# One-hot matmul lookup for eight 1000-row tables, and selection matmuls in place of the split-embedding transposes

A Trainium2 kernel in raw Bass, reviewed for correctness before it was run.

## The reference

~~~python
import numpy as np
import jax
import jax.numpy as jnp
def _softmax(x, axis=-1):
    return jax.nn.softmax(x, axis=axis)
def _gelu(x):
    return jax.nn.gelu(x, approximate=True)
def _silu(x):
    return jax.nn.silu(x)
def _sigmoid(x):
    return jax.nn.sigmoid(x)
def _layernorm(x, axis=-1, eps=1e-05):
    m = jnp.mean(x, axis=axis, keepdims=True)
    v = jnp.var(x, axis=axis, keepdims=True)
    return (x - m) / jnp.sqrt(v + eps)
def _scatter_add(tgt, idx, src, axis=0):
    return tgt.at[idx].add(src)
def _segment_sum(src, seg, n):
    return jax.ops.segment_sum(src, seg, n)
kernel_name = 'mk_dlrm_tower_d1_rec_r8_d5c9ba'
def setup_inputs(seed: int=0):
    np.random.seed(seed)
    _w = jnp.asarray
    def _rec_inputs():
        import jax
        import jax.numpy as jnp
        _tk = jax.random.key(seed)
        dense_ctx = jax.random.normal(jax.random.fold_in(_tk, 190), (512, 16), jnp.float32)
        ids = jnp.stack([jax.random.randint(jax.random.fold_in(_tk, 200 + f), (512,), 0, v, jnp.int32) for f, v in enumerate([1250, 1250, 12500, 12500, 1250, 1000, 12500, 125000, 1250, 125000, 1000, 1000, 1000, 1000, 12500, 1000, 125000, 12500, 12500, 1000, 125000, 1250, 125000, 1000, 1250, 12500, 1000, 1250, 125000, 12500, 12500, 1250, 1000, 1250, 1250, 12500, 1000, 1250, 12500, 1000])], axis=1)
        tbl_0 = 0.05 * jax.random.normal(jax.random.fold_in(_tk, 500 + 0), (1250, 32), jnp.float32)
        tbl_1 = 0.05 * jax.random.normal(jax.random.fold_in(_tk, 500 + 1), (1250, 32), jnp.float32)
        tbl_2 = 0.05 * jax.random.normal(jax.random.fold_in(_tk, 500 + 2), (12500, 32), jnp.float32)
        tbl_3 = 0.05 * jax.random.normal(jax.random.fold_in(_tk, 500 + 3), (12500, 32), jnp.float32)
        tbl_4 = 0.05 * jax.random.normal(jax.random.fold_in(_tk, 500 + 4), (1250, 32), jnp.float32)
        tbl_5 = 0.05 * jax.random.normal(jax.random.fold_in(_tk, 500 + 5), (1000, 32), jnp.float32)
        tbl_6 = 0.05 * jax.random.normal(jax.random.fold_in(_tk, 500 + 6), (12500, 32), jnp.float32)
        tbl_7 = 0.05 * jax.random.normal(jax.random.fold_in(_tk, 500 + 7), (125000, 32), jnp.float32)
        tbl_8 = 0.05 * jax.random.normal(jax.random.fold_in(_tk, 500 + 8), (1250, 32), jnp.float32)
        tbl_9 = 0.05 * jax.random.normal(jax.random.fold_in(_tk, 500 + 9), (125000, 32), jnp.float32)
        tbl_10 = 0.05 * jax.random.normal(jax.random.fold_in(_tk, 500 + 10), (1000, 32), jnp.float32)
        tbl_11 = 0.05 * jax.random.normal(jax.random.fold_in(_tk, 500 + 11), (1000, 32), jnp.float32)
        tbl_12 = 0.05 * jax.random.normal(jax.random.fold_in(_tk, 500 + 12), (1000, 32), jnp.float32)
        tbl_13 = 0.05 * jax.random.normal(jax.random.fold_in(_tk, 500 + 13), (1000, 32), jnp.float32)
        tbl_14 = 0.05 * jax.random.normal(jax.random.fold_in(_tk, 500 + 14), (12500, 32), jnp.float32)
        tbl_15 = 0.05 * jax.random.normal(jax.random.fold_in(_tk, 500 + 15), (1000, 32), jnp.float32)
        tbl_16 = 0.05 * jax.random.normal(jax.random.fold_in(_tk, 500 + 16), (125000, 32), jnp.float32)
        tbl_17 = 0.05 * jax.random.normal(jax.random.fold_in(_tk, 500 + 17), (12500, 32), jnp.float32)
        tbl_18 = 0.05 * jax.random.normal(jax.random.fold_in(_tk, 500 + 18), (12500, 32), jnp.float32)
        tbl_19 = 0.05 * jax.random.normal(jax.random.fold_in(_tk, 500 + 19), (1000, 32), jnp.float32)
        tbl_20 = 0.05 * jax.random.normal(jax.random.fold_in(_tk, 500 + 20), (125000, 32), jnp.float32)
        tbl_21 = 0.05 * jax.random.normal(jax.random.fold_in(_tk, 500 + 21), (1250, 32), jnp.float32)
        tbl_22 = 0.05 * jax.random.normal(jax.random.fold_in(_tk, 500 + 22), (125000, 32), jnp.float32)
        tbl_23 = 0.05 * jax.random.normal(jax.random.fold_in(_tk, 500 + 23), (1000, 32), jnp.float32)
        tbl_24 = 0.05 * jax.random.normal(jax.random.fold_in(_tk, 500 + 24), (1250, 32), jnp.float32)
        tbl_25 = 0.05 * jax.random.normal(jax.random.fold_in(_tk, 500 + 25), (12500, 32), jnp.float32)
        tbl_26 = 0.05 * jax.random.normal(jax.random.fold_in(_tk, 500 + 26), (1000, 32), jnp.float32)
        tbl_27 = 0.05 * jax.random.normal(jax.random.fold_in(_tk, 500 + 27), (1250, 32), jnp.float32)
        tbl_28 = 0.05 * jax.random.normal(jax.random.fold_in(_tk, 500 + 28), (125000, 32), jnp.float32)
        tbl_29 = 0.05 * jax.random.normal(jax.random.fold_in(_tk, 500 + 29), (12500, 32), jnp.float32)
        tbl_30 = 0.05 * jax.random.normal(jax.random.fold_in(_tk, 500 + 30), (12500, 32), jnp.float32)
        tbl_31 = 0.05 * jax.random.normal(jax.random.fold_in(_tk, 500 + 31), (1250, 32), jnp.float32)
        tbl_32 = 0.05 * jax.random.normal(jax.random.fold_in(_tk, 500 + 32), (1000, 32), jnp.float32)
        tbl_33 = 0.05 * jax.random.normal(jax.random.fold_in(_tk, 500 + 33), (1250, 32), jnp.float32)
        tbl_34 = 0.05 * jax.random.normal(jax.random.fold_in(_tk, 500 + 34), (1250, 32), jnp.float32)
        tbl_35 = 0.05 * jax.random.normal(jax.random.fold_in(_tk, 500 + 35), (12500, 32), jnp.float32)
        tbl_36 = 0.05 * jax.random.normal(jax.random.fold_in(_tk, 500 + 36), (1000, 32), jnp.float32)
        tbl_37 = 0.05 * jax.random.normal(jax.random.fold_in(_tk, 500 + 37), (1250, 32), jnp.float32)
        tbl_38 = 0.05 * jax.random.normal(jax.random.fold_in(_tk, 500 + 38), (12500, 32), jnp.float32)
        tbl_39 = 0.05 * jax.random.normal(jax.random.fold_in(_tk, 500 + 39), (1000, 32), jnp.float32)
        _rk = jax.random.fold_in(_tk, 7)
        W_top1 = 0.0354441 * jax.random.normal(jax.random.fold_in(_tk, 801), (796, 512), jnp.float32)
        W_top2 = 0.0441942 * jax.random.normal(jax.random.fold_in(_tk, 802), (512, 256), jnp.float32)
        W_top3 = 0.0625 * jax.random.normal(jax.random.fold_in(_tk, 803), (256, 1), jnp.float32)
        b_top1 = jnp.zeros((512,), jnp.float32)
        b_top2 = jnp.zeros((256,), jnp.float32)
        return (dense_ctx, ids, tbl_0, tbl_1, tbl_2, tbl_3, tbl_4, tbl_5, tbl_6, tbl_7, tbl_8, tbl_9, tbl_10, tbl_11, tbl_12, tbl_13, tbl_14, tbl_15, tbl_16, tbl_17, tbl_18, tbl_19, tbl_20, tbl_21, tbl_22, tbl_23, tbl_24, tbl_25, tbl_26, tbl_27, tbl_28, tbl_29, tbl_30, tbl_31, tbl_32, tbl_33, tbl_34, tbl_35, tbl_36, tbl_37, tbl_38, tbl_39, W_top1, b_top1, W_top2, b_top2, W_top3)
    dense_ctx, ids, tbl_0, tbl_1, tbl_2, tbl_3, tbl_4, tbl_5, tbl_6, tbl_7, tbl_8, tbl_9, tbl_10, tbl_11, tbl_12, tbl_13, tbl_14, tbl_15, tbl_16, tbl_17, tbl_18, tbl_19, tbl_20, tbl_21, tbl_22, tbl_23, tbl_24, tbl_25, tbl_26, tbl_27, tbl_28, tbl_29, tbl_30, tbl_31, tbl_32, tbl_33, tbl_34, tbl_35, tbl_36, tbl_37, tbl_38, tbl_39, W_top1, b_top1, W_top2, b_top2, W_top3 = _rec_inputs()
    def _L0_rec_setup():
        import jax, jax.numpy as jnp
        import numpy as np
        NUM_FIELDS = 40
        EMBED_DIM = 32
        BATCH = 512
        NUM_PAIRS = NUM_FIELDS * (NUM_FIELDS - 1) // 2
        key = jax.random.key(seed)
        k1, k2 = jax.random.split(key)
        inputs = jax.random.normal(k1, (BATCH, NUM_FIELDS, EMBED_DIM), dtype=jnp.float32)
        std = (2.0 / (EMBED_DIM + EMBED_DIM)) ** 0.5
        bilinear_matrices = jax.random.normal(k2, (NUM_PAIRS, EMBED_DIM, EMBED_DIM), dtype=jnp.float32) * std
        return {'inputs': inputs, 'bilinear_matrices': bilinear_matrices}
    _L0_rec_all = _L0_rec_setup()
    _L0_rec_in = {k: v for k, v in _L0_rec_all.items() if k in ('bilinear_matrices',)}
    del _L0_rec_all
    return {'dense_ctx': dense_ctx, 'ids': ids, 'tbl_0': tbl_0, 'tbl_1': tbl_1, 'tbl_2': tbl_2, 'tbl_3': tbl_3, 'tbl_4': tbl_4, 'tbl_5': tbl_5, 'tbl_6': tbl_6, 'tbl_7': tbl_7, 'tbl_8': tbl_8, 'tbl_9': tbl_9, 'tbl_10': tbl_10, 'tbl_11': tbl_11, 'tbl_12': tbl_12, 'tbl_13': tbl_13, 'tbl_14': tbl_14, 'tbl_15': tbl_15, 'tbl_16': tbl_16, 'tbl_17': tbl_17, 'tbl_18': tbl_18, 'tbl_19': tbl_19, 'tbl_20': tbl_20, 'tbl_21': tbl_21, 'tbl_22': tbl_22, 'tbl_23': tbl_23, 'tbl_24': tbl_24, 'tbl_25': tbl_25, 'tbl_26': tbl_26, 'tbl_27': tbl_27, 'tbl_28': tbl_28, 'tbl_29': tbl_29, 'tbl_30': tbl_30, 'tbl_31': tbl_31, 'tbl_32': tbl_32, 'tbl_33': tbl_33, 'tbl_34': tbl_34, 'tbl_35': tbl_35, 'tbl_36': tbl_36, 'tbl_37': tbl_37, 'tbl_38': tbl_38, 'tbl_39': tbl_39, 'W_top1': W_top1, 'b_top1': b_top1, 'W_top2': W_top2, 'b_top2': b_top2, 'W_top3': W_top3, 'L0_rec_bilinear_matrices': _L0_rec_in['bilinear_matrices']}
def reference(dense_ctx, ids, tbl_0, tbl_1, tbl_2, tbl_3, tbl_4, tbl_5, tbl_6, tbl_7, tbl_8, tbl_9, tbl_10, tbl_11, tbl_12, tbl_13, tbl_14, tbl_15, tbl_16, tbl_17, tbl_18, tbl_19, tbl_20, tbl_21, tbl_22, tbl_23, tbl_24, tbl_25, tbl_26, tbl_27, tbl_28, tbl_29, tbl_30, tbl_31, tbl_32, tbl_33, tbl_34, tbl_35, tbl_36, tbl_37, tbl_38, tbl_39, W_top1, b_top1, W_top2, b_top2, W_top3, L0_rec_bilinear_matrices):
    import jax
    import jax.numpy as jnp
    def _L0_rec_ref(inputs, bilinear_matrices):
        import jax, jax.numpy as jnp
        import numpy as np
        NUM_FIELDS = 40
        EMBED_DIM = 32
        BATCH = 512
        NUM_PAIRS = NUM_FIELDS * (NUM_FIELDS - 1) // 2
        num_fields = inputs.shape[1]
        iidx, jidx = jnp.triu_indices(num_fields, k=1)
        xi = inputs[:, iidx, :]
        xj = inputs[:, jidx, :]
        out = jnp.einsum('bpd,pde,bpe->bp', xi, bilinear_matrices, xj)
        return out
    e = jnp.stack([tbl_0[ids[:, 0]], tbl_1[ids[:, 1]], tbl_2[ids[:, 2]], tbl_3[ids[:, 3]], tbl_4[ids[:, 4]], tbl_5[ids[:, 5]], tbl_6[ids[:, 6]], tbl_7[ids[:, 7]], tbl_8[ids[:, 8]], tbl_9[ids[:, 9]], tbl_10[ids[:, 10]], tbl_11[ids[:, 11]], tbl_12[ids[:, 12]], tbl_13[ids[:, 13]], tbl_14[ids[:, 14]], tbl_15[ids[:, 15]], tbl_16[ids[:, 16]], tbl_17[ids[:, 17]], tbl_18[ids[:, 18]], tbl_19[ids[:, 19]], tbl_20[ids[:, 20]], tbl_21[ids[:, 21]], tbl_22[ids[:, 22]], tbl_23[ids[:, 23]], tbl_24[ids[:, 24]], tbl_25[ids[:, 25]], tbl_26[ids[:, 26]], tbl_27[ids[:, 27]], tbl_28[ids[:, 28]], tbl_29[ids[:, 29]], tbl_30[ids[:, 30]], tbl_31[ids[:, 31]], tbl_32[ids[:, 32]], tbl_33[ids[:, 33]], tbl_34[ids[:, 34]], tbl_35[ids[:, 35]], tbl_36[ids[:, 36]], tbl_37[ids[:, 37]], tbl_38[ids[:, 38]], tbl_39[ids[:, 39]]], axis=1)
    z = _L0_rec_ref(e, L0_rec_bilinear_matrices)
    z = z.reshape(z.shape[0], -1)
    h = jnp.concatenate([z, dense_ctx], axis=1)
    h = jnp.maximum(h @ W_top1 + b_top1, 0.0)
    h = jnp.maximum(h @ W_top2 + b_top2, 0.0)
    y = h @ W_top3
    return y
_drawn_inputs = setup_inputs
def setup_inputs(seed=0):
    import zlib
    import numpy as np
    out = dict(_drawn_inputs(seed))
    spreads = {'b_top1': (0.0, 0.1), 'b_top2': (0.0, 0.1)}
    factors = {'tbl_0': 3.704,
     'tbl_1': 3.172,
     'tbl_2': 3.43,
     'tbl_3': 2.856,
     'tbl_4': 3.14,
     'tbl_5': 2.919,
     'tbl_6': 3.229,
     'tbl_7': 3.428,
     'tbl_8': 2.954,
     'tbl_9': 3.058,
     'tbl_10': 3.258,
     'tbl_11': 3.574,
     'tbl_12': 2.974,
     'tbl_13': 3.109,
     'tbl_14': 3.019,
     'tbl_15': 3.233,
     'tbl_16': 3.286,
     'tbl_17': 3.249,
     'tbl_18': 3.375,
     'tbl_19': 3.219,
     'tbl_20': 2.944,
     'tbl_21': 3.303,
     'tbl_22': 3.203,
     'tbl_23': 3.095,
     'tbl_24': 3.319,
     'tbl_25': 3.318,
     'tbl_26': 2.992,
     'tbl_27': 3.328,
     'tbl_28': 3.032,
     'tbl_29': 3.071,
     'tbl_30': 3.295,
     'tbl_31': 3.026,
     'tbl_32': 3.316,
     'tbl_33': 3.293,
     'tbl_34': 3.105,
     'tbl_35': 3.047,
     'tbl_36': 3.652,
     'tbl_37': 3.404,
     'tbl_38': 3.448,
     'tbl_39': 3.19}
    for name, (base, spread) in spreads.items():
        noise = np.random.default_rng([zlib.crc32(name.encode()), seed]).standard_normal(out[name].shape)
        drawn = base * np.exp(spread * noise) if base else spread * noise
        out[name] = jnp.asarray(drawn.astype(out[name].dtype))
    for name, factor in factors.items():
        out[name] = (out[name] * factor).astype(out[name].dtype)
    return out
~~~

## The kernel before

This version passed the check below.

~~~python
from contextlib import ExitStack
import numpy as np
import concourse.bass as bass
from concourse import mybir
F32 = mybir.dt.float32
F32R = mybir.dt.float32r
I32 = mybir.dt.int32
ALU = mybir.AluOpType
ACT = mybir.ActivationFunctionType
P = 128
D = 32
FB = P // D
B = 512
BT = B // P
F = 40
NK = F // FB
F_PAIRS = F * (F - 1) // 2
DENSE = 16
N1, N2 = 512, 256
M1, M2 = N1 // P, N2 // P
ORDER = list(range(F))
def tile_plan():
    tiles = []
    for k in range(NK):
        for s in range(FB):
            targets = list(range(k if s == 0 else k + 1))
            tiles += [(k, s, i) for i in (targets if s % 2 == 0 else targets[::-1])]
    return tiles
TILES = tile_plan()
NT = len(TILES)
NG = NT // 2
assert NT % 2 == 0
NBURST = -(-NT // FB)
BPC = D // FB
NC = -(-NBURST // BPC)
SLOTS = NK * (NK + 1) // 2
LAST_GROUP = {}
FIRST_TILE = {}
for _t, (_k, _s, _i) in enumerate(TILES):
    LAST_GROUP[_k, _s] = _t // 2
    FIRST_TILE.setdefault((_k, _s), _t)
E_RING, W_RING, WS_RING, PROD_RING = 4, 2, 6, 4
SPLIT_AFTER = {8: 13, 9: 12}
TR_AFTER = {8: 14, 9: 14}
def step_plan():
    of_block = [[] for _ in range(NK)]
    for g in range(NG):
        of_block[TILES[2 * g + 1][0]].append(g)
    steps = []
    bursts = 0
    for k in range(NK):
        if ("split", k) not in steps:
            steps.append(("split", k))
        if ("transpose", k) not in steps:
            steps.append(("transpose", k))
        for n, g in enumerate(of_block[k]):
            steps.append(("group", g))
            while 2 * bursts + 1 <= g - 2:
                steps.append(("burst", bursts))
                bursts += 1
            if SPLIT_AFTER.get(k + 1, NG) == n:
                steps.append(("split", k + 1))
            if TR_AFTER.get(k + 1, NG) == n:
                steps.append(("transpose", k + 1))
    steps += [("burst", m) for m in range(bursts, NBURST)]
    return steps
STEPS = step_plan()
def z_row(t, target):
    m = t // FB
    return P * (m // BPC) + D * (t % FB) + FB * (m % BPC) + target
def dlrm_tower(nc, ids, tables, w_pairs, dense_t, w1, b1, w2, b2, w3, out):
    ctx = ExitStack()
    with ctx:
        def sb(name, shape, dt=F32):
            return ctx.enter_context(nc.sbuf_tensor(name, shape, dt))
        def sem(name):
            return ctx.enter_context(nc.semaphore(name))
        idx = sb("idx", [P, BT * F], I32)
        emb = sb("emb", [P, E_RING, BT, P])
        emb_hl = sb("emb_hl", [P, 2, BT * FB, 2, 2, D], F32R)
        xt = sb("xt", [P, NK, B])
        mov = sb("mov", [P, 2, FB, B], F32R)
        w_raw = sb("w_raw", [P, W_RING, NK * P])
        w_hi = sb("w_hi", [P, W_RING, NK * P], F32R)
        w_lo = sb("w_lo", [P, W_RING, NK * P], F32R)
        w_st = sb("w_st", [P, WS_RING, NK * P], F32R)
        prod = sb("prod", [P, PROD_RING, 2 * B])
        ones = sb("ones", [P, BPC * D])
        ident = sb("ident", [P, P])
        zt = sb("zt", [P, NC, B])
        dense_sb = sb("dense_sb", [DENSE, B])
        w1_sb = sb("w1_sb", [P, NC, N1])
        w1d_sb = sb("w1d_sb", [DENSE, N1])
        w2_sb = sb("w2_sb", [P, M1, N2])
        w3_sb = sb("w3_sb", [P, M2])
        b1_sb = sb("b1_sb", [P, M1])
        b2_sb = sb("b2_sb", [P, M2])
        h1 = sb("h1", [P, M1, B])
        h2 = sb("h2", [P, M2, B])
        y_sb = sb("y_sb", [1, B])
        ps_t = [ctx.enter_context(nc.psum_tensor(f"ps_t{n}", [P, 2 * B], F32)) for n in range(2)]
        ps_tr = [ctx.enter_context(nc.psum_tensor(f"ps_tr{n}", [P, B], F32)) for n in range(2)]
        ps_z = [ctx.enter_context(nc.psum_tensor(f"ps_z{n}", [P, B], F32)) for n in range(2)]
        ids_in = sem("ids_in")
        gathered = [sem(f"gathered{k}") for k in range(NK)]
        w_in = [sem(f"w_in{n}") for n in range(W_RING)]
        w_hi_made, w_lo_made = sem("w_hi_made"), sem("w_lo_made")
        restacked = [sem(f"restacked{n}") for n in range(WS_RING)]
        mlp_in = sem("mlp_in")
        ident_zero, ident_made = sem("ident_zero"), sem("ident_made")
        ones_zero, ones_made = sem("ones_zero"), sem("ones_made")
        x_hi_made, x_lo_made = sem("x_hi_made"), sem("x_lo_made")
        transposed = sem("transposed")
        moved = sem("moved")
        t_made = sem("t_made")
        multiplied = sem("multiplied")
        summed = sem("summed")
        z_moved = sem("z_moved")
        h1_made, h1_act, h1_dve = sem("h1_made"), sem("h1_act"), sem("h1_dve")
        h2_made, h2_act, h2_dve = sem("h2_made"), sem("h2_act"), sem("h2_dve")
        y_made, y_moved, y_out = sem("y_made"), sem("y_moved"), sem("y_out")
        block = ctx.enter_context(nc.Block())
        def slot0(k):
            return k * (k + 1) // 2
        def emb_twice(k):
            return emb[:, k % E_RING, :, :].rearrange("p t (f a d) -> p (t f) a d", a=1, d=D).broadcast_to([P, BT * FB, 2, D])
        @block.sync
        def _(sp):
            sp.dma_start(idx[:, :].rearrange("p (t f) -> p t f", t=BT),
                         ids.rearrange("(t p) f -> p t f", p=P)).then_inc(ids_in, 16)
            def load_weights(k):
                n = (k + 1) * P
                if k >= W_RING:
                    sp.wait_ge(w_hi_made, k - W_RING + 1)
                    sp.wait_ge(w_lo_made, k - W_RING + 1)
                sp.dma_start(w_raw[:, k % W_RING, 0:n],
                             w_pairs[:, slot0(k) * P:slot0(k) * P + n]).then_inc(w_in[k % W_RING], 16)
            for k in range(W_RING):
                load_weights(k)
            for k in range(NK):
                n = (k + 1) * P
                for s in range(FB):
                    stage = FB * k + s
                    slot = stage % WS_RING
                    if s == 0:
                        sp.wait_ge(w_hi_made, k + 1)
                        sp.wait_ge(w_lo_made, k + 1)
                    if stage >= WS_RING:
                        before = divmod(stage - WS_RING, FB)
                        if before in LAST_GROUP:
                            sp.wait_ge(t_made, LAST_GROUP[before] + 1)
                        else:
                            sp.wait_ge(restacked[slot], 64)
                    for c in range(4):
                        part = w_hi if c < 2 else w_lo
                        sp.dma_start(w_st[c * D:(c + 1) * D, slot, 0:n].bitcast(F32),
                                     part[s * D:(s + 1) * D, k % W_RING, 0:n].bitcast(F32)).then_inc(restacked[slot], 16)
                if k + W_RING < NK:
                    load_weights(k + W_RING)
                if k == 0:
                    sp.dma_start(w1_sb[:, :, :], w1[0:NC * P, :].rearrange("(c p) n -> p c n", p=P)).then_inc(mlp_in, 16)
                    sp.dma_start(w1d_sb[:, :], w1[NC * P:NC * P + DENSE, :]).then_inc(mlp_in, 16)
                    sp.dma_start(dense_sb[:, :], dense_t).then_inc(mlp_in, 16)
                    sp.dma_start(w2_sb[:, :, :], w2.rearrange("(c p) n -> p c n", p=P)).then_inc(mlp_in, 16)
                    sp.dma_start(w3_sb[:, :], w3).then_inc(mlp_in, 16)
                    sp.dma_start(b1_sb[:, :], b1).then_inc(mlp_in, 16)
                    sp.dma_start(b2_sb[:, :], b2).then_inc(mlp_in, 16)
            sp.wait_ge(y_moved, 1)
            sp.dma_start(out.rearrange("b o -> o b"), y_sb[:, :]).then_inc(y_out, 16)
            sp.wait_ge(y_out, 16)
        MLP_LOADS = 7 * 16
        @block.gpsimd
        def _(pool):
            nc.gpsimd.memset(ident[:, :], 0.0).then_inc(ident_zero, 1)
            pool.wait_ge(ident_zero, 1)
            nc.gpsimd.affine_select(out=ident[:, :], in_=ident[:, :], compare_op=ALU.not_equal, fill=1.0,
                                    base=0, pattern=[[-1, P]], channel_multiplier=1).then_inc(ident_made, 1)
            pool.wait_ge(ids_in, 16)
            for k in range(NK):
                if k >= E_RING:
                    pool.wait_ge(x_lo_made, k - E_RING + 1)
                    pool.wait_ge(transposed, (FB + 1) * (k - E_RING) + 1)
                for u in range(FB):
                    field = ORDER[FB * k + u]
                    for t in range(BT):
                        at = t * F + field
                        nc.gpsimd.indirect_dma_start(
                            emb[:, k % E_RING, t, u * D:(u + 1) * D], None, tables[field],
                            bass.IndirectOffsetOnAxis(ap=idx[:, at:at + 1], axis=0)).then_inc(gathered[k], 16)
        GATHERED = FB * BT * 16
        @block.scalar
        def _(act):
            def split_weights(k):
                act.wait_ge(w_in[k % W_RING], 16 * (k // W_RING + 1))
                if k >= W_RING:
                    for stage in range(FB * (k - W_RING), FB * (k - W_RING + 1)):
                        act.wait_ge(restacked[stage % WS_RING], 64 * (stage // WS_RING + 1))
                n = (k + 1) * P
                nc.scalar.activation(w_hi[:, k % W_RING, 0:n], w_raw[:, k % W_RING, 0:n], ACT.Copy).then_inc(w_hi_made, 1)
            for k in range(W_RING):
                split_weights(k)
            for what, k in STEPS:
                if what == "split":
                    act.wait_ge(gathered[k], GATHERED)
                    if k >= 2:
                        act.wait_ge(transposed, (FB + 1) * (k - 1))
                    nc.scalar.activation(emb_hl[:, k % 2, :, :, 0, :], emb_twice(k), ACT.Copy).then_inc(x_hi_made, 1)
                elif what == "transpose":
                    for u in range(FB + 1):
                        n = (FB + 1) * k + u
                        act.wait_ge(transposed, n + 1)
                        if u == 0:
                            o = xt[:, k, :]
                        else:
                            o = mov[:, k % 2, u - 1, :]
                            if (k - 2, u - 1) in LAST_GROUP:
                                act.wait_ge(t_made, LAST_GROUP[k - 2, u - 1] + 1)
                        nc.scalar.activation(o, ps_tr[n % 2][:, :], ACT.Copy).then_inc(moved, 1)
                    if 1 <= k and k + 1 < NK:
                        split_weights(k + 1)
                elif what == "burst" and (k % BPC == BPC - 1 or k == NBURST - 1):
                    c = k // BPC
                    act.wait_ge(summed, k + 1)
                    nc.scalar.activation(zt[:, c, :], ps_z[c % 2][:, :], ACT.Copy).then_inc(z_moved, 1)
            act.wait_ge(mlp_in, MLP_LOADS)
            for m in range(0, M1, 2):
                act.wait_ge(h1_made, m + 1)
                nc.scalar.activation(h1[:, m, :], ps_t[m // 2][:, 0:B], ACT.Relu, bias=b1_sb[:, m:m + 1]).then_inc(h1_act, 1)
            act.wait_ge(h2_made, 1)
            nc.scalar.activation(h2[:, 0, :], ps_tr[0][:, :], ACT.Relu, bias=b2_sb[:, 0:1]).then_inc(h2_act, 1)
        @block.vector
        def _(dve):
            nc.vector.memset(ones[:, :], 0.0).then_inc(ones_zero, 1)
            dve.wait_ge(ones_zero, 1)
            for g in range(FB):
                nc.vector.memset(ones[g * D:(g + 1) * D, g::D + FB], 1.0).then_inc(ones_made, 1)
            def split_weights(k):
                n = (k + 1) * P
                dve.wait_ge(w_hi_made, k + 1)
                if k >= W_RING:
                    for stage in range(FB * (k - W_RING), FB * (k - W_RING + 1)):
                        dve.wait_ge(restacked[stage % WS_RING], 64 * (stage // WS_RING + 1))
                nc.vector.tensor_tensor(w_lo[:, k % W_RING, 0:n], w_raw[:, k % W_RING, 0:n],
                                        w_hi[:, k % W_RING, 0:n].bitcast(F32), ALU.subtract).then_inc(w_lo_made, 1)
            for k in range(W_RING):
                split_weights(k)
            for what, k in STEPS:
                if what == "split":
                    dve.wait_ge(gathered[k], GATHERED)
                    dve.wait_ge(x_hi_made, k + 1)
                    if k >= 2:
                        dve.wait_ge(transposed, (FB + 1) * (k - 1))
                    nc.vector.tensor_tensor(emb_hl[:, k % 2, :, :, 1, :], emb_twice(k),
                                            emb_hl[:, k % 2, :, :, 0, :].bitcast(F32), ALU.subtract).then_inc(x_lo_made, 1)
                elif what == "transpose":
                    if 1 <= k and k + 1 < NK:
                        split_weights(k + 1)
                elif what == "group":
                    g = k
                    (ka, _, ia), (kb, _, ib) = TILES[2 * g], TILES[2 * g + 1]
                    if g == 0 or kb != TILES[2 * g - 1][0]:
                        dve.wait_ge(moved, (FB + 1) * kb + 1)
                    dve.wait_ge(t_made, g + 1)
                    if g >= PROD_RING:
                        dve.wait_ge(summed, (g - PROD_RING) // 2 + 1)
                    t_in = ps_t[g % 2][:, :].rearrange("p (i b) -> p i b", i=2)
                    o = prod[:, g % PROD_RING, :].rearrange("p (i b) -> p i b", i=2)
                    if ia == ib:
                        x_in = xt[:, ia:ia + 1, :].broadcast_to([P, 2, B])
                    else:
                        x_in = xt[:, min(ia, ib):max(ia, ib) + 1, :]
                    nc.vector.tensor_tensor(o, t_in, x_in, ALU.mult).then_inc(multiplied, 1)
            dve.wait_ge(mlp_in, MLP_LOADS)
            for m in range(1, M1, 2):
                dve.wait_ge(h1_made, m + 1)
                nc.vector.tensor_scalar(h1[:, m, :], ps_t[m // 2][:, B:2 * B], b1_sb[:, m:m + 1], 0.0,
                                        ALU.add, ALU.max).then_inc(h1_dve, 1)
            dve.wait_ge(h2_made, 2)
            nc.vector.tensor_scalar(h2[:, 1, :], ps_tr[1][:, :], b2_sb[:, 1:2], 0.0,
                                    ALU.add, ALU.max).then_inc(h2_dve, 1)
            dve.wait_ge(y_made, 1)
            nc.vector.tensor_copy(y_sb[:, :], ps_z[0][0:1, :]).then_inc(y_moved, 1)
        @block.tensor
        def _(pe):
            pe.wait_ge(ident_made, 1)
            for what, k in STEPS:
                if what == "transpose":
                    for u in range(FB + 1):
                        n = (FB + 1) * k + u
                        if u == 0:
                            pe.wait_ge(gathered[k], GATHERED)
                        if u == 1:
                            pe.wait_ge(x_hi_made, k + 1)
                            pe.wait_ge(x_lo_made, k + 1)
                        if n >= 2:
                            pe.wait_ge(moved, n - 1)
                        for t in range(BT):
                            if u == 0:
                                src = emb[:, k % E_RING, t, :]
                            else:
                                src = emb_hl[:, k % 2, t * FB + u - 1, :, :, :].rearrange("p a c d -> p (a c d)").bitcast(F32)
                            last = nc.tensor.transpose(ps_tr[n % 2][:, t * P:(t + 1) * P], src, ident[:, :])
                        last.then_inc(transposed, 1)
                elif what == "group":
                    g = k
                    if g >= 2:
                        pe.wait_ge(multiplied, g - 1)
                    (_, _, ia), (_, _, ib) = TILES[2 * g], TILES[2 * g + 1]
                    for t in (2 * g, 2 * g + 1):
                        kk, s, i = TILES[t]
                        stage = FB * kk + s
                        if t == FIRST_TILE[kk, s]:
                            pe.wait_ge(restacked[stage % WS_RING], 64 * (stage // WS_RING + 1))
                            pe.wait_ge(moved, (FB + 1) * kk + s + 2)
                        half = (t % 2) if ia <= ib else 1 - t % 2
                        last = nc.tensor.matmul(ps_t[g % 2][:, half * B:(half + 1) * B],
                                                w_st[:, stage % WS_RING, i * P:(i + 1) * P],
                                                mov[:, kk % 2, s, :], start=True, stop=True)
                    last.then_inc(t_made, 1)
                elif what == "burst":
                    m = k
                    if m == 0:
                        pe.wait_ge(ones_made, FB)
                    pe.wait_ge(multiplied, min(2 * m + 2, NG))
                    c, v = divmod(m, BPC)
                    if v == 0 and c >= 2:
                        pe.wait_ge(z_moved, c - 1)
                    for t in range(FB * m, min(FB * (m + 1), NT)):
                        q = t % FB
                        (_, _, ia), (_, _, ib) = TILES[t // 2 * 2], TILES[t // 2 * 2 + 1]
                        half = (t % 2) if ia <= ib else 1 - t % 2
                        last = nc.tensor.matmul(ps_z[c % 2][q * D:(q + 1) * D, :], ones[:, v * D:(v + 1) * D],
                                                prod[:, t // 2 % PROD_RING, half * B:(half + 1) * B],
                                                start=(v == 0), stop=(v == BPC - 1 or t + FB >= NT))
                    last.then_inc(summed, 1)
            pe.wait_ge(mlp_in, MLP_LOADS)
            pe.wait_ge(multiplied, NG)
            pe.wait_ge(z_moved, NC)
            for m in range(M1):
                o = ps_t[m // 2][:, (m % 2) * B:(m % 2 + 1) * B]
                nc.tensor.matmul(o, w1d_sb[:, m * P:(m + 1) * P], dense_sb[:, :], start=True, stop=False)
                for c in range(NC):
                    last = nc.tensor.matmul(o, w1_sb[:, c, m * P:(m + 1) * P], zt[:, c, :], start=False, stop=(c == NC - 1))
                last.then_inc(h1_made, 1)
            pe.wait_ge(moved, (FB + 1) * NK)
            pe.wait_ge(h1_act, M1 // 2)
            pe.wait_ge(h1_dve, M1 // 2)
            for m in range(M2):
                for c in range(M1):
                    last = nc.tensor.matmul(ps_tr[m][:, :], w2_sb[:, c, m * P:(m + 1) * P], h1[:, c, :],
                                            start=(c == 0), stop=(c == M1 - 1))
                last.then_inc(h2_made, 1)
            pe.wait_ge(h2_act, 1)
            pe.wait_ge(h2_dve, 1)
            for c in range(M2):
                last = nc.tensor.matmul(ps_z[0][0:1, :], w3_sb[:, c:c + 1], h2[:, c, :], start=(c == 0), stop=(c == M2 - 1))
            last.then_inc(y_made, 1)
def pair_index():
    i, j = np.triu_indices(F, k=1)
    at = np.zeros((F, F), np.int64)
    at[i, j] = np.arange(F_PAIRS)
    return at
def laid_out_weights(w):
    at = pair_index()
    o = np.zeros((FB, D, SLOTS, FB, D), w.dtype)
    for k in range(NK):
        for s in range(FB):
            src = ORDER[FB * k + s]
            for i in range(k + 1):
                for u in range(FB):
                    if FB * i + u < FB * k + s:
                        tgt = ORDER[FB * i + u]
                        m = w[at[tgt, src]].T if tgt < src else w[at[src, tgt]]
                        o[s, :, k * (k + 1) // 2 + i, u, :] = m
    return o.reshape(P, SLOTS * P)
def laid_out_w1(w1):
    at = pair_index()
    o = np.zeros((NC * P + DENSE, w1.shape[1]), w1.dtype)
    for t, (k, s, i) in enumerate(TILES):
        for u in range(FB):
            if FB * i + u < FB * k + s:
                a, b = sorted((ORDER[FB * i + u], ORDER[FB * k + s]))
                o[z_row(t, u)] = w1[at[a, b]]
    o[NC * P:] = w1[F_PAIRS:]
    return o
def kernel(**inputs):
    import concourse.bacc as bacc
    from concourse.bass_utils import run_bass_kernel_spmd
    a = {n: np.asarray(v) for n, v in inputs.items()}
    arrays = {
        "ids": a["ids"],
        "w_pairs": laid_out_weights(a["L0_rec_bilinear_matrices"]),
        "dense_t": np.ascontiguousarray(a["dense_ctx"].T),
        "w1": laid_out_w1(a["W_top1"]),
        "b1": np.ascontiguousarray(a["b_top1"].reshape(M1, P).T),
        "w2": a["W_top2"],
        "b2": np.ascontiguousarray(a["b_top2"].reshape(M2, P).T),
        "w3": np.ascontiguousarray(a["W_top3"].reshape(M2, P).T),
    }
    for f in range(F):
        arrays[f"tbl_{f}"] = a[f"tbl_{f}"]
    nc = bacc.Bacc("TRN2", target_bir_lowering=False, num_devices=1)
    ap = {n: nc.dram_tensor(n, v.shape, mybir.dt.from_np(v.dtype), kind="ExternalInput").ap() for n, v in arrays.items()}
    out = nc.dram_tensor("y", (B, 1), F32, kind="ExternalOutput").ap()
    dlrm_tower(nc, ap["ids"], [ap[f"tbl_{f}"] for f in range(F)], ap["w_pairs"], ap["dense_t"], ap["w1"], ap["b1"],
               ap["w2"], ap["b2"], ap["w3"], out)
    r = run_bass_kernel_spmd(nc, [arrays], core_ids=[0])
    return r.results[0]["y"]
~~~

## The change

The first two field blocks are reordered to hold eight 1000-row tables. Those tables are loaded whole into SBUF and looked up by one-hot matmuls, so the early blocks need no indirect gathers. In every block the embedding is split into a float32r high and low part in the transposed layout. Constant selection matrices then place each field's high and low rows into `mov`. To make room, the MLP activations and output reuse `prod`, the `w_st` ring shrinks to five slots, and each block's transpose and restack become separate steps, for blocks 2 to 9 inside the previous block's groups.

~~~diff
--- before.py
+++ after.py
@@ -17,9 +17,17 @@
 F_PAIRS = F * (F - 1) // 2
 DENSE = 16
 N1, N2 = 512, 256
 M1, M2 = N1 // P, N2 // P
-ORDER = list(range(F))
+ROWS = [1250, 1250, 12500, 12500, 1250, 1000, 12500, 125000, 1250, 125000, 1000, 1000, 1000, 1000, 12500, 1000, 125000,
+        12500, 12500, 1000, 125000, 1250, 125000, 1000, 1250, 12500, 1000, 1250, 125000, 12500, 12500, 1250, 1000, 1250,
+        1250, 12500, 1000, 1250, 12500, 1000]
+OH_BLOCKS = 2
+OH_ROWS = 1000
+OH_CHUNKS = 8
+OH_P = OH_ROWS // OH_CHUNKS
+OH_FIELDS = [f for f in range(F) if ROWS[f] == OH_ROWS][:FB * OH_BLOCKS]
+ORDER = OH_FIELDS + [f for f in range(F) if f not in OH_FIELDS]
 def tile_plan():
     tiles = []
     for k in range(NK):
         for s in range(FB):
@@ -38,47 +46,51 @@
 FIRST_TILE = {}
 for _t, (_k, _s, _i) in enumerate(TILES):
     LAST_GROUP[_k, _s] = _t // 2
     FIRST_TILE.setdefault((_k, _s), _t)
-E_RING, W_RING, WS_RING, PROD_RING = 4, 2, 6, 4
-SPLIT_AFTER = {8: 13, 9: 12}
-TR_AFTER = {8: 14, 9: 14}
+E_RING, W_RING, WS_RING, PROD_RING, OH_RING = 4, 2, 5, 4, 8
+XT_AFTER = {2: 0, 3: 1, 4: 4, 5: 6, 6: 8, 7: 9, 8: 8, 9: 8}
+SEL_AFTER = {2: 2, 3: 3, 4: 6, 5: 8, 6: 10, 7: 11, 8: 10, 9: 10}
 def step_plan():
     of_block = [[] for _ in range(NK)]
     for g in range(NG):
         of_block[TILES[2 * g + 1][0]].append(g)
     steps = []
     bursts = 0
     for k in range(NK):
-        if ("split", k) not in steps:
-            steps.append(("split", k))
-        if ("transpose", k) not in steps:
-            steps.append(("transpose", k))
+        for step in ("transpose", "restack"):
+            if (step, k) not in steps:
+                steps.append((step, k))
         for n, g in enumerate(of_block[k]):
             steps.append(("group", g))
             while 2 * bursts + 1 <= g - 2:
                 steps.append(("burst", bursts))
                 bursts += 1
-            if SPLIT_AFTER.get(k + 1, NG) == n:
-                steps.append(("split", k + 1))
-            if TR_AFTER.get(k + 1, NG) == n:
+            if XT_AFTER.get(k + 1, NG) == n:
                 steps.append(("transpose", k + 1))
+            if SEL_AFTER.get(k + 1, NG) == n:
+                steps.append(("restack", k + 1))
     steps += [("burst", m) for m in range(bursts, NBURST)]
     return steps
 STEPS = step_plan()
 def z_row(t, target):
     m = t // FB
     return P * (m // BPC) + D * (t % FB) + FB * (m % BPC) + target
-def dlrm_tower(nc, ids, tables, w_pairs, dense_t, w1, b1, w2, b2, w3, out):
+def dlrm_tower(nc, ids, ids_t, tables, w_pairs, dense_t, w1, b1, w2, b2, w3, out):
     ctx = ExitStack()
     with ctx:
         def sb(name, shape, dt=F32):
             return ctx.enter_context(nc.sbuf_tensor(name, shape, dt))
         def sem(name):
             return ctx.enter_context(nc.semaphore(name))
         idx = sb("idx", [P, BT * F], I32)
         emb = sb("emb", [P, E_RING, BT, P])
-        emb_hl = sb("emb_hl", [P, 2, BT * FB, 2, 2, D], F32R)
+        tbl_oh = sb("tbl_oh", [P, FB * OH_BLOCKS, OH_CHUNKS, D])
+        ids_oh = sb("ids_oh", [P, FB, B], I32)
+        ramp = sb("ramp", [P, OH_CHUNKS])
+        hot = sb("hot", [P, OH_RING, B])
+        x_part = sb("x_part", [P, 2, 2, B], F32R)
+        sel = sb("sel", [P, 2, FB, P], F32R)
         xt = sb("xt", [P, NK, B])
         mov = sb("mov", [P, 2, FB, B], F32R)
         w_raw = sb("w_raw", [P, W_RING, NK * P])
         w_hi = sb("w_hi", [P, W_RING, NK * P], F32R)
@@ -94,11 +106,11 @@
         w2_sb = sb("w2_sb", [P, M1, N2])
         w3_sb = sb("w3_sb", [P, M2])
         b1_sb = sb("b1_sb", [P, M1])
         b2_sb = sb("b2_sb", [P, M2])
-        h1 = sb("h1", [P, M1, B])
-        h2 = sb("h2", [P, M2, B])
-        y_sb = sb("y_sb", [1, B])
+        h1 = prod[:, 0:2, :].rearrange("p r (h b) -> p (r h) b", b=B)
+        h2 = prod[:, 2, :].rearrange("p (h b) -> p h b", b=B)
+        y_sb = prod[0:1, 3, 0:B]
         ps_t = [ctx.enter_context(nc.psum_tensor(f"ps_t{n}", [P, 2 * B], F32)) for n in range(2)]
         ps_tr = [ctx.enter_context(nc.psum_tensor(f"ps_tr{n}", [P, B], F32)) for n in range(2)]
         ps_z = [ctx.enter_context(nc.psum_tensor(f"ps_z{n}", [P, B], F32)) for n in range(2)]
         ids_in = sem("ids_in")
@@ -108,8 +120,12 @@
         restacked = [sem(f"restacked{n}") for n in range(WS_RING)]
         mlp_in = sem("mlp_in")
         ident_zero, ident_made = sem("ident_zero"), sem("ident_made")
         ones_zero, ones_made = sem("ones_zero"), sem("ones_made")
+        sel_zero, sel_made, ramp_made = sem("sel_zero"), sem("sel_made"), sem("ramp_made")
+        ids_oh_in = [sem(f"ids_oh_in{k}") for k in range(OH_BLOCKS)]
+        tbl_in = [sem(f"tbl_in{k}") for k in range(OH_BLOCKS)]
+        hot_made, hot_used = sem("hot_made"), sem("hot_used")
         x_hi_made, x_lo_made = sem("x_hi_made"), sem("x_lo_made")
         transposed = sem("transposed")
         moved = sem("moved")
         t_made = sem("t_made")
@@ -121,10 +137,8 @@
         y_made, y_moved, y_out = sem("y_made"), sem("y_moved"), sem("y_out")
         block = ctx.enter_context(nc.Block())
         def slot0(k):
             return k * (k + 1) // 2
-        def emb_twice(k):
-            return emb[:, k % E_RING, :, :].rearrange("p t (f a d) -> p (t f) a d", a=1, d=D).broadcast_to([P, BT * FB, 2, D])
         @block.sync
         def _(sp):
             sp.dma_start(idx[:, :].rearrange("p (t f) -> p t f", t=BT),
                          ids.rearrange("(t p) f -> p t f", p=P)).then_inc(ids_in, 16)
@@ -136,8 +150,12 @@
                 sp.dma_start(w_raw[:, k % W_RING, 0:n],
                              w_pairs[:, slot0(k) * P:slot0(k) * P + n]).then_inc(w_in[k % W_RING], 16)
             for k in range(W_RING):
                 load_weights(k)
+                if k < OH_BLOCKS:
+                    for s in range(FB):
+                        sp.dma_start(tbl_oh[0:OH_P, FB * k + s, :, :],
+                                     tables[ORDER[FB * k + s]].rearrange("(p c) d -> p c d", c=OH_CHUNKS)).then_inc(tbl_in[k], 16)
             for k in range(NK):
                 n = (k + 1) * P
                 for s in range(FB):
                     stage = FB * k + s
@@ -174,12 +192,13 @@
             nc.gpsimd.memset(ident[:, :], 0.0).then_inc(ident_zero, 1)
             pool.wait_ge(ident_zero, 1)
             nc.gpsimd.affine_select(out=ident[:, :], in_=ident[:, :], compare_op=ALU.not_equal, fill=1.0,
                                     base=0, pattern=[[-1, P]], channel_multiplier=1).then_inc(ident_made, 1)
+            nc.gpsimd.iota(ramp[:, :], pattern=[[1, OH_CHUNKS]], base=0, channel_multiplier=OH_CHUNKS,
+                           allow_small_or_imprecise_dtypes=True).then_inc(ramp_made, 1)
             pool.wait_ge(ids_in, 16)
-            for k in range(NK):
-                if k >= E_RING:
-                    pool.wait_ge(x_lo_made, k - E_RING + 1)
+            for k in range(OH_BLOCKS, NK):
+                if k >= OH_BLOCKS + E_RING:
                     pool.wait_ge(transposed, (FB + 1) * (k - E_RING) + 1)
                 for u in range(FB):
                     field = ORDER[FB * k + u]
                     for t in range(BT):
@@ -196,27 +215,31 @@
                     for stage in range(FB * (k - W_RING), FB * (k - W_RING + 1)):
                         act.wait_ge(restacked[stage % WS_RING], 64 * (stage // WS_RING + 1))
                 n = (k + 1) * P
                 nc.scalar.activation(w_hi[:, k % W_RING, 0:n], w_raw[:, k % W_RING, 0:n], ACT.Copy).then_inc(w_hi_made, 1)
+            def load_ids(k):
+                for s in range(FB):
+                    at = ids_t[ORDER[FB * k + s]:ORDER[FB * k + s] + 1, :].broadcast_to([OH_P, B])
+                    act.dma_start(ids_oh[0:OH_P, s, :], at).then_inc(ids_oh_in[k], 16)
+            load_ids(0)
             for k in range(W_RING):
                 split_weights(k)
             for what, k in STEPS:
-                if what == "split":
-                    act.wait_ge(gathered[k], GATHERED)
-                    if k >= 2:
-                        act.wait_ge(transposed, (FB + 1) * (k - 1))
-                    nc.scalar.activation(emb_hl[:, k % 2, :, :, 0, :], emb_twice(k), ACT.Copy).then_inc(x_hi_made, 1)
-                elif what == "transpose":
-                    for u in range(FB + 1):
-                        n = (FB + 1) * k + u
+                if what == "transpose":
+                    n = (FB + 1) * k
+                    act.wait_ge(transposed, n + 1)
+                    nc.scalar.activation(x_part[:, k % 2, 0, :], ps_tr[n % 2][:, :], ACT.Copy).then_inc(x_hi_made, 1)
+                    nc.scalar.activation(xt[:, k, :], ps_tr[n % 2][:, :], ACT.Copy).then_inc(moved, 1)
+                    if k + 1 < OH_BLOCKS:
+                        act.wait_ge(hot_made, OH_CHUNKS * FB * (k + 1))
+                        load_ids(k + 1)
+                elif what == "restack":
+                    for s in range(FB):
+                        n = (FB + 1) * k + 1 + s
                         act.wait_ge(transposed, n + 1)
-                        if u == 0:
-                            o = xt[:, k, :]
-                        else:
-                            o = mov[:, k % 2, u - 1, :]
-                            if (k - 2, u - 1) in LAST_GROUP:
-                                act.wait_ge(t_made, LAST_GROUP[k - 2, u - 1] + 1)
-                        nc.scalar.activation(o, ps_tr[n % 2][:, :], ACT.Copy).then_inc(moved, 1)
+                        if (k - 2, s) in LAST_GROUP:
+                            act.wait_ge(t_made, LAST_GROUP[k - 2, s] + 1)
+                        nc.scalar.activation(mov[:, k % 2, s, :], ps_tr[n % 2][:, :], ACT.Copy).then_inc(moved, 1)
                     if 1 <= k and k + 1 < NK:
                         split_weights(k + 1)
                 elif what == "burst" and (k % BPC == BPC - 1 or k == NBURST - 1):
                     c = k // BPC
@@ -231,8 +254,9 @@
         @block.vector
         def _(dve):
             nc.vector.memset(ones[:, :], 0.0).then_inc(ones_zero, 1)
             dve.wait_ge(ones_zero, 1)
+            nc.vector.memset(sel[:, :, :, :].bitcast(F32), 0.0).then_inc(sel_zero, 1)
             for g in range(FB):
                 nc.vector.memset(ones[g * D:(g + 1) * D, g::D + FB], 1.0).then_inc(ones_made, 1)
             def split_weights(k):
                 n = (k + 1) * P
@@ -241,19 +265,35 @@
                     for stage in range(FB * (k - W_RING), FB * (k - W_RING + 1)):
                         dve.wait_ge(restacked[stage % WS_RING], 64 * (stage // WS_RING + 1))
                 nc.vector.tensor_tensor(w_lo[:, k % W_RING, 0:n], w_raw[:, k % W_RING, 0:n],
                                         w_hi[:, k % W_RING, 0:n].bitcast(F32), ALU.subtract).then_inc(w_lo_made, 1)
+            dve.wait_ge(sel_zero, 1)
+            dve.wait_ge(ident_made, 1)
+            for part in range(2):
+                for s in range(FB):
+                    o = sel[:, part, s, :].rearrange("p (c a d) -> p c a d", c=2, a=2)[:, :, part, :]
+                    nc.vector.tensor_copy(o, ident[:, s * D:(s + 1) * D].rearrange("p (c d) -> p c d", c=1)
+                                          .broadcast_to([P, 2, D])).then_inc(sel_made, 1)
             for k in range(W_RING):
                 split_weights(k)
+            def one_hots(k):
+                dve.wait_ge(ramp_made, 1)
+                dve.wait_ge(ids_oh_in[k], FB * 16)
+                for c in range(OH_CHUNKS):
+                    for s in range(FB):
+                        n = (k * OH_CHUNKS + c) * FB + s
+                        if n >= OH_RING:
+                            dve.wait_ge(hot_used, n - OH_RING + 1)
+                        nc.vector.tensor_scalar(hot[0:OH_P, n % OH_RING, :], ids_oh[0:OH_P, s, :],
+                                                ramp[0:OH_P, c:c + 1], None, ALU.is_equal).then_inc(hot_made, 1)
             for what, k in STEPS:
-                if what == "split":
-                    dve.wait_ge(gathered[k], GATHERED)
+                if what == "transpose":
+                    if k < OH_BLOCKS:
+                        one_hots(k)
                     dve.wait_ge(x_hi_made, k + 1)
-                    if k >= 2:
-                        dve.wait_ge(transposed, (FB + 1) * (k - 1))
-                    nc.vector.tensor_tensor(emb_hl[:, k % 2, :, :, 1, :], emb_twice(k),
-                                            emb_hl[:, k % 2, :, :, 0, :].bitcast(F32), ALU.subtract).then_inc(x_lo_made, 1)
-                elif what == "transpose":
+                    dve.wait_ge(moved, (FB + 1) * k + 1)
+                    nc.vector.tensor_tensor(x_part[:, k % 2, 1, :], xt[:, k, :], x_part[:, k % 2, 0, :].bitcast(F32),
+                                            ALU.subtract).then_inc(x_lo_made, 1)
                     if 1 <= k and k + 1 < NK:
                         split_weights(k + 1)
                 elif what == "group":
                     g = k
@@ -284,23 +324,38 @@
         def _(pe):
             pe.wait_ge(ident_made, 1)
             for what, k in STEPS:
                 if what == "transpose":
-                    for u in range(FB + 1):
-                        n = (FB + 1) * k + u
-                        if u == 0:
-                            pe.wait_ge(gathered[k], GATHERED)
-                        if u == 1:
-                            pe.wait_ge(x_hi_made, k + 1)
-                            pe.wait_ge(x_lo_made, k + 1)
+                    n = (FB + 1) * k
+                    if n >= 2:
+                        pe.wait_ge(moved, n - 1)
+                    if k < OH_BLOCKS:
+                        pe.wait_ge(tbl_in[k], FB * 16)
+                        for c in range(OH_CHUNKS):
+                            for s in range(FB):
+                                r = (k * OH_CHUNKS + c) * FB + s
+                                pe.wait_ge(hot_made, r + 1)
+                                last = nc.tensor.matmul(ps_tr[n % 2][s * D:(s + 1) * D, :], tbl_oh[0:OH_P, FB * k + s, c, :],
+                                                        hot[0:OH_P, r % OH_RING, :], start=(c == 0), stop=(c == OH_CHUNKS - 1))
+                                last.then_inc(hot_used, 1)
+                        pe.wait_ge(hot_used, FB * OH_CHUNKS * (k + 1))
+                        nc.tensor.nop().then_inc(transposed, 1)
+                    else:
+                        pe.wait_ge(gathered[k], GATHERED)
+                        for t in range(BT):
+                            last = nc.tensor.transpose(ps_tr[n % 2][:, t * P:(t + 1) * P], emb[:, k % E_RING, t, :], ident[:, :])
+                        last.then_inc(transposed, 1)
+                elif what == "restack":
+                    pe.wait_ge(sel_made, 2 * FB)
+                    pe.wait_ge(x_hi_made, k + 1)
+                    pe.wait_ge(x_lo_made, k + 1)
+                    for s in range(FB):
+                        n = (FB + 1) * k + 1 + s
                         if n >= 2:
                             pe.wait_ge(moved, n - 1)
-                        for t in range(BT):
-                            if u == 0:
-                                src = emb[:, k % E_RING, t, :]
-                            else:
-                                src = emb_hl[:, k % 2, t * FB + u - 1, :, :, :].rearrange("p a c d -> p (a c d)").bitcast(F32)
-                            last = nc.tensor.transpose(ps_tr[n % 2][:, t * P:(t + 1) * P], src, ident[:, :])
+                        for part in range(2):
+                            last = nc.tensor.matmul(ps_tr[n % 2][:, :], sel[:, part, s, :], x_part[:, k % 2, part, :],
+                                                    start=(part == 0), stop=(part == 1))
                         last.then_inc(transposed, 1)
                 elif what == "group":
                     g = k
                     if g >= 2:
@@ -388,8 +443,9 @@
     from concourse.bass_utils import run_bass_kernel_spmd
     a = {n: np.asarray(v) for n, v in inputs.items()}
     arrays = {
         "ids": a["ids"],
+        "ids_t": np.ascontiguousarray(a["ids"].T),
         "w_pairs": laid_out_weights(a["L0_rec_bilinear_matrices"]),
         "dense_t": np.ascontiguousarray(a["dense_ctx"].T),
         "w1": laid_out_w1(a["W_top1"]),
         "b1": np.ascontiguousarray(a["b_top1"].reshape(M1, P).T),
@@ -401,8 +457,8 @@
         arrays[f"tbl_{f}"] = a[f"tbl_{f}"]
     nc = bacc.Bacc("TRN2", target_bir_lowering=False, num_devices=1)
     ap = {n: nc.dram_tensor(n, v.shape, mybir.dt.from_np(v.dtype), kind="ExternalInput").ap() for n, v in arrays.items()}
     out = nc.dram_tensor("y", (B, 1), F32, kind="ExternalOutput").ap()
-    dlrm_tower(nc, ap["ids"], [ap[f"tbl_{f}"] for f in range(F)], ap["w_pairs"], ap["dense_t"], ap["w1"], ap["b1"],
+    dlrm_tower(nc, ap["ids"], ap["ids_t"], [ap[f"tbl_{f}"] for f in range(F)], ap["w_pairs"], ap["dense_t"], ap["w1"], ap["b1"],
                ap["w2"], ap["b2"], ap["w3"], out)
     r = run_bass_kernel_spmd(nc, [arrays], core_ids=[0])
     return r.results[0]["y"]
~~~

## The check

The check is the build for the chip, then a run in the instruction-level simulator with its race detector on. The run must end, and the outputs must be finite and agree with the reference within bounds. The ways it can end:

A. it passes
B. a data race: two accesses to the same memory (SBUF, PSUM or DRAM) that nothing orders, a PSUM bank conflict among them
C. a semaphore race: a wait that different increments can meet, or an increment or clear that is not ordered with a wait and can change what the wait sees
D. deadlock or hang: instructions wait on each other for ever, whether the build finds the cycle, the simulator stops, or the run times out
E. NaN or inf turns up in an output or on the way
F. wrong values: finite, but they differ from the reference by more than the check allows
G. a read of memory that was never written or still holds another tile's data, or an access out of bounds
H. the build refuses the kernel: no space, an operand or instruction that the hardware rules do not allow, or a check of the builder such as low-precision accumulation
I. the chip stops the program with an error

## The review, before the run

**Space.** The removed `emb_hl`, `h1`, `h2`, `y_sb` and one `w_st` slot free 35,840 bytes per partition. The new `tbl_oh`, `ids_oh`, `ramp`, `hot`, `x_part` and `sel` cost 45,088. The total goes from 192,672 to 201,920 bytes. The Trainium skill's SBUF page gives about 208 KiB usable, so it fits. PSUM still takes exactly eight banks.

**Deadlock between transpose and restack.** DVE runs `split_weights(k + 1)` in "transpose" k and waits for `w_hi_made`. ACT now produces that only at the end of "restack" k.
- Let transpose k follow group X. `SEL_AFTER` is `XT_AFTER` + 2 in every entry, so PE must run X+1 and X+2 while DVE is stalled.
- Group X+2 needs `multiplied` ≥ X+1, and DVE finished X before stalling.
- Bursts after X+2 satisfy 2m+1 ≤ X, so they need at most X+1. This has no slack but closes; three groups would hang.
- Blocks 1 to 8 hold 4, 5, 8, 9, 12, 13, 16 and 17 groups, so every insertion index exists.
- PE's restack k needs `x_lo_made`, which DVE increments before stalling.
- ACT's split at restack k needs SP past block k-1's stages. The last of those waits on `LAST_GROUP[k-2, 2]`, already issued.

**`w_st` ring of five.** Stage 5 follows the empty stage (0,0) and takes the `restacked[slot], 64` branch. Every later stage waits for the last group of stage-5. Targets `64 * (stage // WS_RING + 1)` match four DMAs of 16.

**One-hot path.**
- `ramp[p,c]` = 8p+c, and `"(p c) d -> p c d"` puts row 8p+c at the same place. Ids below 1000 are exact in fp32.
- Only 125 partitions of `hot` and `tbl_oh` are written, and only those are read.
- `hot` reuse waits `hot_used` ≥ n-7, the matmul eight earlier. PE waits `hot_made` ≥ r+1.
- The four interleaved accumulations use different quadrants of one bank. By the skill's PSUM page each `start` clears only its bank and quadrant; the bursts already do this.
- The `nop` raising `transposed` follows `pe.wait_ge(hot_used, FB * OH_CHUNKS * (k + 1))`, so all 32 matmuls have completed.
- `ids_oh` is reloaded after `hot_made` ≥ 32, with its own semaphore per block; each is waited at its full 64.

**Restack.** `sel` columns are (copy, hi/lo, d), so `mov` rows are hi, lo, hi, lo. This matches the old layout and `w_st`'s hi, hi, lo, lo rows. The sums are a value plus zero, and the copy to float32r keeps representable values. `sel` is zeroed, waited on through `sel_zero`, then filled; PE waits for all eight copies.

**`ps_tr`, `x_part`, `mov`.** `transposed` and `moved` each advance five per block in n order, and PE waits `moved` ≥ n-1 before reusing a bank. The extra `x_hi` read is ordered by PE's `x_hi_made` wait before n = 5k+2. `x_part[k % 2]` is rewritten after `transposed` ≥ 5k+1, behind restack k-2 on PE. `mov` keeps its `t_made` guard and its readers wait 5k+s+2.

**Gathers.** These start at block 2. Slot reuse waits for block k-4's transpose, now the only reader of `emb`.

**`prod` aliases.** `h1`, `h2` and `y_sb` are written after `h1_made`, `h2_made` and `y_made`. PE raises these behind all bursts and `multiplied` ≥ NG.

**Field order.** `ROWS` equals the reference list. `laid_out_weights` transposes when target < source, `laid_out_w1` sorts the pair, and gathers index `ORDER`.

**Least trust.** The build's acceptance of new forms: `memset(sel[...].bitcast(F32), 0.0)` feeding a float32r matmul, the PE `nop` with an increment, and the int32 `is_equal` against an fp32 pointer scalar. `w_st` is likewise filled through an F32 bitcast, though by DMA. No line shown forbids any of these.

A 0.71, B 0.04, C 0.03, D 0.05, E 0.01, F 0.04, G 0.02, H 0.09, I 0.01

Forecast: A

## The result

The version passed the check.

## Why

The check ended normally with accurate, finite output and no reported race. No variant with a part left out was run, so the reasons below come from reading the code.

**DVE stalled between transpose and restack.** In DVE's "transpose" k, `split_weights(k + 1)` begins with `dve.wait_ge(w_hi_made, k + 1)`, which with that argument means k + 2. ACT raises that only at the end of its "restack" k, which needs `transposed` from PE's restack.
- Let transpose k stand after group X. The tables put restack k after group X+2.
- PE must therefore run X+1 and X+2 while DVE is stalled. Group X+2 waits `pe.wait_ge(multiplied, g - 1)`, which is X+1 increments, and DVE has finished groups 0 to X.
- Bursts after X+2 satisfy 2m+1 ≤ X and need at most X+1 increments.
- By the code, a distance of three would make PE wait for a multiply that DVE issues only after the stall, so PE, ACT and DVE would wait on each other for ever (not run).
- For k = 9 the bound is absent, because `if 1 <= k and k + 1 < NK` skips the split.

**PSUM bank of the one-hot lookup.** Each of the 32 matmuls of a block increments `hot_used`. PE then runs `pe.wait_ge(hot_used, FB * OH_CHUNKS * (k + 1))` before `nc.tensor.nop().then_inc(transposed, 1)`. The Trainium skill's PSUM page says a trailing nop's increment alone does not mean the matmuls are complete; the wait supplies that. Without it, ACT's copy could read a bank still being written (not run). The four interleaved sums sit in four quadrants, and the same page limits the clearing by a first matmul to its bank and the quadrants it writes.

**Rings of the lookup.** One-hot n waits for `hot_used` ≥ n-7, which is the matmul of n-8, the previous owner of its slot. `ids_oh` is one buffer for two blocks. ACT reloads it after `act.wait_ge(hot_made, OH_CHUNKS * FB * (k + 1))`, which is 32, so all reads of the first block are over. Each block has its own semaphore, met only at the full 64.

**`ps_tr`.** Each block gives five increments to `transposed` and five to `moved`, in n order. Bank n % 2 is rewritten after `moved` ≥ n-1. ACT reads the bank of n = 5k twice; the `x_part` copy precedes the `xt` copy, and PE also waits `x_hi_made` before it writes that bank at n = 5k+2.

**`w_st` with five slots.** Stage 5 succeeds stage 0, which has no tiles, and takes the `restacked[slot], 64` branch. Later stages wait for the last group of stage-5.

**`prod` reused by the MLP.** `h1`, `h2` and `y_sb` are written after `h1_made`, `h2_made` and `y_made`. PE reaches the first only after `pe.wait_ge(multiplied, NG)` and after all bursts.

**Values.** `ramp` holds 8p+c, and `"(p c) d -> p c d"` puts row 8p+c at the same place, so one product per id is the table row and the rest are zero. `sel` yields rows hi, lo, hi, lo, against hi, hi, lo, lo in `w_st`, so all four partial products appear once.

**Space.** The buffers come to 201,920 bytes per partition. With separate `h1`, `h2` and `y_sb` they would be 216,256, above the roughly 208 KiB the skill's SBUF page calls usable.

The evidence does not show the margin in accuracy, the time gained, or which of these guards is strictly needed.

## On a chip

The pass does not show how a chip rounds the float32r operands of the selection and pair matmuls, nor the speed; nothing shown settles either. The ordering rests on the code: the `nop` that raises `transposed` stands behind a wait on increments carried by the matmuls themselves.

## The review in hindsight

The forecast was right. The step that decided it was counting what PE may do while DVE is stalled in `split_weights(k + 1)`: "PE must run X+1 and X+2 while DVE is stalled", set against the increments already made. That closed one likely hang with numbers.

The check of the `nop` against the wait on `hot_used` closed one likely data race, and the byte count closed the space question.

One small inaccuracy: the review applies the two-group limit to all entries. For block 9 DVE splits no further weights, so that last entry has no such stall. This makes the code safer than stated and does not touch the forecast.

The doubt about the build, on the F32 bitcast `memset`, the `nop` and the int32 `is_equal`, could not be settled from the lines shown; the pass settled it.

## What to carry to other kernels

When one step of a software pipeline is split into two, list what each engine now waits for between the halves, and count how much other work must pass while it is stalled. Compare that count with the ring depth of the work in between. Where a sequencer-only instruction such as a `nop` signals completion, look for a wait on increments attached to the real producers just before it. When a scratch ring is reused for later results, check that the signal behind the first new write covers every earlier reader and writer.
